# A change to a kernel

A Trainium2 kernel in raw Bass. Each change is traced through the code before it is run; then its result is given, and at the end why.

## The inputs

From the reference program:

~~~python
kernel_name = 'mk_macaron_d2_jaxref_r8_0972d0'
~~~

The reference program's inputs, by name, type and shape:

~~~text
L0_attn_u: float32 [1, 2048, 512]
L0_attn_Lambda_ri: float32 [64, 2]
L0_attn_p_ri: float32 [64, 2]
L0_attn_q_ri: float32 [64, 2]
L0_attn_Vc_ri: float32 [64, 64, 2]
L0_attn_Ct_ri: float32 [1, 64, 2]
L0_attn_Bp: float32 [64, 1]
L0_attn_D: float32 [1]
L0_attn_log_step: float32 [1]
L0_ffn_qweight: int32 [512, 384]
L0_ffn_weight_scale: float32 [512, 1]
L0_ffn_weight_zero_point: float32 [512, 1]
L0_ffn_bias: float32 [512]
L1_attn_Lambda_ri: float32 [64, 2]
L1_attn_p_ri: float32 [64, 2]
L1_attn_q_ri: float32 [64, 2]
L1_attn_Vc_ri: float32 [64, 64, 2]
L1_attn_Ct_ri: float32 [1, 64, 2]
L1_attn_Bp: float32 [64, 1]
L1_attn_D: float32 [1]
L1_attn_log_step: float32 [1]
L1_ffn_W_gate: float32 [1376, 512]
L1_ffn_W_up: float32 [1376, 512]
L1_ffn_W_down: float32 [512, 1376]
~~~

## The kernel

This version passes the check below. Parts that the changes do not touch are left out, as marked.

~~~python
from contextlib import ExitStack
from dataclasses import dataclass
import numpy as np
import concourse.bass as bass
from concourse import mybir
F32 = mybir.dt.float32
F32R = mybir.dt.float32r
I32 = mybir.dt.int32
BF16 = mybir.dt.bfloat16
ALU = mybir.AluOpType
ACT = mybir.ActivationFunctionType
AX = mybir.AxisListType
P = 128
ROWS = 2048
D = 512
F = 1376
NS = 64
EPS = 1e-5
TILES = ROWS // P
KT = D // P
FT = (F + P - 1) // P
CONST_COLUMNS = 5
BLK = 4
STATS_AHEAD, RSTD_AHEAD, NORM_AHEAD, XT_AHEAD, BIAS_AHEAD = 7, 6, 5, 4, 1
LN_SLOTS = 8
SECOND_AT = TILES + 2
XT_SLOTS = 4
EMB_SLOTS = 2
UNITS = 4
UTILES = 8
STEPS = UNITS * FT
PASSES = 2 * FT
WD_RING = 3
HALF_D = D // 2
S4, A22, A11, A12, S2, S1, S3 = range(7)
A21_RAW = S4
RAW_BLOCKS = 4
FIRST_OPERANDS, LAST_OPERANDS = (A11, S3 + 1), (S4, A22 + 1)
# ... lines 39 to 41 left out
READS = 7
HALF = KT // 2
# ... lines 44 to 47 left out
NPLUS = 8 * P
FOLD = NPLUS + 2 * KT
TABCOLS = FOLD + HALF
PARCOLS = BP0 + NS
@dataclass(frozen=True)
class Item:
    kind: str
    layer: int
    tile: int
    number: int
    x_from: tuple
def unit_tile(u, half, r):
    return UTILES * (u % 2) + 2 * r + half
def plan_items():
    items, last, counts = [], {}, {"light": 0, "prep": 0}
    def light(kind, layer, tile):
        n = counts["light"]
        items.append(Item(kind, layer, tile, n, last.get(tile, ("load", 0))))
        last[tile] = ("light", n + 1)
        counts["light"] = n + 1
    def prep(tile):
        items.append(Item("prep", 0, tile, counts["prep"], last[tile]))
        counts["prep"] += 1
    def ffn(u):
        for half in range(2):
            for r in range(BLK):
                last[unit_tile(u, half, r)] = ("ffn", UTILES * u + BLK * half + r + 1)
    for t in range(TILES):
        light("quant", 0, t)
    for t in range(TILES):
        light("conv", 0, t)
    after = {UTILES - 1 + p: (p,) for p in range(UTILES)}
    for t in range(TILES):
        light("quant", 0, t)
        for p in after.get(t, ()):
            prep(p)
    before_units = len(items)
    starts = {0: before_units}
    for t in range(UTILES, TILES):
        prep(t)
    ffn(0)
    starts[1] = len(items)
    for t in range(UTILES):
        light("conv", 1, t)
    for t in range(UTILES):
        prep(t)
    ffn(1)
    starts[2] = len(items)
    for t in range(UTILES, TILES):
        light("conv", 1, t)
    for t in range(UTILES, TILES):
        prep(t)
    starts[3] = len(items)
    return items, before_units, starts
ITEMS, PRE, UNIT_ITEMS = plan_items()
LIGHTS_BEFORE_UNITS = 3 * TILES
EMBEDDED = {0: 0, 1: UTILES, 2: UTILES, 3: 0}
STATS_OF_STEP = {u: {f: [] for f in range(FT)} for u in range(UNITS)}
for _u in range(UNITS - 1):
    for _e in range(EMBEDDED[_u]):
        STATS_OF_STEP[_u][_e].append(UNIT_ITEMS[_u] + _e)
    for _p in range(UTILES):
        _f = 7 + _p // 2 if EMBEDDED[_u] else 1 + _p
        STATS_OF_STEP[_u][_f].append(UNIT_ITEMS[_u] + EMBEDDED[_u] + _p)
PAIR_BEFORE_PASS = {-1: 0, 1: 1, 3: 2, 5: 3}
def pair_items(pair):
    u, s = pair // BLK, pair % BLK
    if u == 0:
        return [n for n in range(PRE) if ITEMS[n].kind == "prep" and ITEMS[n].number // 2 == pair]
    n = UNIT_ITEMS[u - 1] + EMBEDDED[u - 1] + 2 * s
    return [n, n + 1]
def is_light(n):
    return ITEMS[n].kind != "prep"
def tp_bank(n):
    if n < PRE:
        return n % 4
    if is_light(n):
        return 2
    s, i = (ITEMS[n].number % UTILES) // 2, ITEMS[n].number % 2
    return (2 if s % 2 == 0 else 0) + i
def embedded_item(u, e):
    return UNIT_ITEMS[u] + e
def build(nc, x_in, params, qweight, qshift, qrows, qbias, wgu, wdown, cos_in, sin_in, omega_in, table_in, out):
    with ExitStack() as ctx:
        cursor = [(nc.sbuf_base + 255) // 256 * 256]
        def overlay(name, shape, dt, at):
            return nc.alloc_sbuf_tensor_at(name, shape, dt, offset=at)
        def nbytes(shape):
            return (int(np.prod(shape[1:])) * 4 + 31) // 32 * 32
        def sb(name, shape, dt):
            at = cursor[0]
            cursor[0] += nbytes(shape)
            return overlay(name, shape, dt, at), at
        def sem(name):
            return ctx.enter_context(nc.semaphore(name))
        X, _ = sb("x_rows", [P, TILES, D], F32)
# ... lines 144 to 155 left out
        GU, _ = sb("gate_up", [P, 3, D], F32)
        TMP1, tmp1_at = sb("pair_work", [P, 3, D], F32)
        LN, _ = sb("normalised", [P, LN_SLOTS, D], F32)
# ... lines 159 to 170 left out
        saved_w = nc.dram_tensor("saved_weights", (FT, P, 2, 7, 2 * P), F32).ap()
        saved_wd = nc.dram_tensor("saved_down", (FT, P, 2, D), F32).ap()
        m1, u2, u3 = SNAP[:, 0, :], SNAP[:, 1, :], SNAP[:, 2, :]
        g0, u1, g1 = GU[:, 0, :], GU[:, 1, :], GU[:, 2, :]
        XF = [overlay(f"pair_first_{i}", [P, 2, P], F32, at) for i, at in enumerate((snap_at, tmp1_at))]
        XG = [overlay(f"pair_second_{i}", [P, 2, P], F32, at + 1024) for i, at in enumerate((snap_at, tmp1_at))]
        TS = [overlay(f"pair_sums_{i}", [P, 4, 2, P], F32, at + 2048) for i, at in enumerate((snap_at, tmp1_at))]
# ... lines 178 to 187 left out
        def scratch(name, shape, dt=F32):
            t = overlay(name, shape, dt, sc[0])
            sc[0] += nbytes(shape)
            return t
# ... lines 192 to 226 left out
        ONES, HALVES = 0, 1
        front = [ctx.enter_context(nc.psum_tensor(f"front{i}", [P, D], F32)) for i in range(4)]
        acc = [ctx.enter_context(nc.psum_tensor(f"acc{i}", [P, D], F32)) for i in range(BLK)]
        def sum_of(k, product):
            return front[(7 * k + product) % 2]
# ... lines 232 to 245 left out
        setup_dve = sem("setup_dve")
# ... lines 247 to 258 left out
        toeplitz_sum = sem("toeplitz_sum")
        toe_ready = sem("toe_ready")
# ... lines 261 to 273 left out
        norm_done = sem("norm_done")
# ... lines 275 to 302 left out
        pass_done = sem("down_pass_done")
        down_ready = sem("down_ready")
        pair_copied = sem("pair_copied")
        pair_hi = sem("pair_hi")
        pair_step = sem("pair_sums_made")
        pair_lo = sem("pair_lo")
        sums_hi = sem("pair_sums_hi")
        sums_lo = sem("pair_sums_lo")
        block = ctx.enter_context(nc.Block())
        x_v = x_in.rearrange("o (t p) d -> p (o t) d", p=P)
        out_v = out.rearrange("o (t p) d -> p (o t) d", p=P)
        LOADS_OF_X = {**{t: x_first_in[t // 2] for t in range(BLK)}, **{t: x_in_sem[t // BLK] for t in range(BLK, TILES)}}
        QUANTS_BEFORE = {0: 0, 2: TILES}
        def x_tile(t):
            return X[:, t:t + 1, :].rearrange("p o d -> p (o d)")
        def wait_rows(eng, n):
            source, count = ITEMS[n].x_from
            if source == "load":
                eng.wait_ge(LOADS_OF_X[ITEMS[n].tile], 16)
            elif source == "light":
                eng.wait_ge(light_updated, count)
            else:
                eng.wait_ge(ffn_updated, count)
        def wait_pass(eng, q):
            if q % FT == FT - 1:
                eng.wait_ge(down_ready, (q // FT + 1) * BLK)
            else:
                eng.wait_ge(pass_done, q // FT * (FT - 1) + q % FT + 1)
        def xt_buffers(n):
            l = ITEMS[n].number
            if n < PRE:
                return XTh[:, :, l % XT_SLOTS, :], XTl[:, :, l % XT_SLOTS, :], XT_SLOTS
            return XEh[:, :, l % EMB_SLOTS, :], XEl[:, :, l % EMB_SLOTS, :], EMB_SLOTS
        def sum_bank(n):
            l = ITEMS[n].number
            if n >= PRE:
                return front[3]
            return acc[l % 2] if l < TILES else acc[(l + 1) % (BLK - 1)]
        def quant_number(n):
            l = ITEMS[n].number
            return l if l < TILES else l - TILES
        def stats_step(dve, n):
            wait_rows(dve, n)
            if n >= LN_SLOTS:
                dve.wait_ge(norm_done, n - LN_SLOTS + 1)
            nc.vector.bn_stats(bnst[:, n % LN_SLOTS, :], x_tile(ITEMS[n].tile)).then_inc(stats_raw, 1)
        def aggregate_step(dve, n):
            dve.wait_ge(stats_raw, n + 1)
            nc.vector.bn_aggr(mv[:, n % LN_SLOTS, :], bnst[:, n % LN_SLOTS, :]).then_inc(stats_ready, 1)
        def rstd_step(pool, n):
            slot = n % LN_SLOTS
            pool.wait_ge(stats_ready, n + 1)
            nc.gpsimd.tensor_tensor(minus_mean[:, slot, :], mv[:, slot, 0:1], consts[:, 2:3], ALU.mult
                                    ).then_inc(mean_negated, 1)
            nc.gpsimd.tensor_tensor(veps[:, slot, :], mv[:, slot, 1:2], consts[:, 0:1], ALU.add).then_inc(eps_added, 1)
            pool.wait_ge(eps_added, n + 1)
            nc.gpsimd.tensor_tensor(rstd[:, slot, :], veps[:, slot, :], consts[:, 1:2], ALU.pow).then_inc(rstd_made, 1)
            pool.wait_ge(rstd_made, n + 1)
            pool.wait_ge(mean_negated, n + 1)
            nc.gpsimd.tensor_tensor(nmr[:, slot, :], minus_mean[:, slot, :], rstd[:, slot, :], ALU.mult
                                    ).then_inc(rstd_ready, 1)
        def norm_step(act, n):
            slot = n % LN_SLOTS
            if n >= LN_SLOTS:
                act.wait_ge(transposed, n - LN_SLOTS + 1)
            act.wait_ge(rstd_ready, n + 1)
            nc.scalar.activation(LN[:, slot, :], x_tile(ITEMS[n].tile), ACT.Identity, bias=nmr[:, slot, :],
                                 scale=rstd[:, slot, :]).then_inc(norm_done, 1)
        def transpose_step(pe, n):
            pe.wait_ge(norm_done, n + 1)
            o = front[tp_bank(n)]
            for j in range(KT):
                last = nc.tensor.transpose(o[:, j * P:(j + 1) * P], LN[:, n % LN_SLOTS, j * P:(j + 1) * P], ident[:])
            last.then_inc(transposed, 1)
        def bank(n):
            return front[tp_bank(n)][:, :].rearrange("p (j r) -> p j r", j=KT)
        def xt_hi_step(act, n):
            hi, _, slots = xt_buffers(n)
            l = ITEMS[n].number
            if l >= slots:
                act.wait_ge(acc_ready, l - slots + 1)
            act.wait_ge(transposed, n + 1)
            nc.scalar.activation(hi, bank(n), ACT.Copy).then_inc(xt_hi_done, 1)
        def xt_lo_step(dve, n):
            hi, lo, _ = xt_buffers(n)
            dve.wait_ge(xt_hi_done, ITEMS[n].number + 1)
            nc.vector.tensor_tensor(lo, bank(n), hi.bitcast(F32), ALU.subtract).then_inc(xt_ready, 1)
        def update_step(dve, n):
            dve.wait_ge(acc_ready, ITEMS[n].number + 1)
            xt = x_tile(ITEMS[n].tile)
            nc.vector.tensor_tensor(xt, sum_bank(n)[:], xt, ALU.add).then_inc(light_updated, 1)
        def operand(t, first, last, s):
            return t[:, first:last, :, s * P:(s + 1) * P]
        def pair_copies(act, pair):
# ... lines 397 to 399 left out
            if pair >= 2:
                act.wait_ge(pair_step, 4 * (pair - 1))
            if pair >= BLK and s == 0:
                act.wait_ge(front_read, READS * FT * (pair // BLK))
            nc.scalar.activation(XF[w][:], bank(a)[:, 0:2, :], ACT.Copy).then_inc(pair_copied, 1)
# ... lines 405 to 424 left out
        def pair_lows(dve, pair):
            s = pair % BLK
            a, b = pair_items(pair)
            nc.vector.tensor_tensor(operand(OPl, B11, B21 + 1, s), bank(a).rearrange("p (h j) r -> p h j r", h=2),
                                    operand(OPh, B11, B21 + 1, s).bitcast(F32), ALU.subtract).then_inc(pair_lo, 1)
            nc.vector.tensor_tensor(operand(OPl, B22, B22 + 1, s), bank(b)[:, 2:4, :].unsqueeze(1),
                                    operand(OPh, B22, B22 + 1, s).bitcast(F32), ALU.subtract).then_inc(pair_lo, 1)
        def sums_hi_step(act, pair):
            act.wait_ge(pair_step, 4 * pair + 4)
            nc.scalar.activation(operand(OPh, T1, T4N + 1, pair % BLK), TS[pair % 2][:], ACT.Copy).then_inc(sums_hi, 1)
        def sums_lo_step(pool, pair, which):
            s, w = pair % BLK, pair % 2
            pool.wait_ge(sums_hi, pair + 1)
            for i in which:
                nc.gpsimd.tensor_tensor(operand(OPl, T1 + i, T1 + i + 1, s), TS[w][:, i:i + 1, :, :],
                                        operand(OPh, T1 + i, T1 + i + 1, s).bitcast(F32), ALU.subtract
                                        ).then_inc(sums_lo, 1)
        def wait_pair_banks(eng, pair):
            eng.wait_ge(pair_lo, 2 * pair + 2)
        def second_of_pair(n):
            return n < PRE and ITEMS[n].kind == "prep" and ITEMS[n].number % 2 == 1
        HI, LO = 0, 1
        def flat(t, k, part, first, last):
            return t[:, k % 2, part, first:last, :].rearrange("p o c -> p (o c)")
        def weight_hi(act, k, first, last):
            if first == A22:
                act.wait_ge(w_in[k % 2], 16 * (k // 2 + 1))
            else:
                act.wait_ge(w_step, 4 * k + 4)
            nc.scalar.activation(flat(W, k, HI, first, last), flat(Wr, k, LO, first, last), ACT.Copy).then_inc(w_hi, 1)
        def weight_hi_raw(act, k):
            weight_hi(act, k, A22, A12 + 1)
        def weight_hi_sums(act, k):
            weight_hi(act, k, S2, S3 + 1)
            weight_hi(act, k, S4, S4 + 1)
        def raw_block(k, i):
            return flat(Wr, k, LO, i, i + 1)
        def weight_sums_a(dve, k):
            dve.wait_ge(w_in[k % 2], 16 * (k // 2 + 1))
            nc.vector.tensor_tensor(raw_block(k, S1), raw_block(k, A21_RAW), raw_block(k, A22), ALU.add).then_inc(w_step, 1)
            nc.vector.tensor_tensor(raw_block(k, S3), raw_block(k, A11), raw_block(k, A21_RAW), ALU.subtract
                                    ).then_inc(w_step, 1)
        def weight_sums_b(dve, k):
            dve.wait_ge(w_step, 4 * k + 2)
            nc.vector.tensor_tensor(raw_block(k, S2), raw_block(k, S1), raw_block(k, A11), ALU.subtract
                                    ).then_inc(w_step, 1)
            dve.wait_ge(w_step, 4 * k + 3)
            nc.vector.tensor_tensor(raw_block(k, S4), raw_block(k, A12), raw_block(k, S2), ALU.subtract
                                    ).then_inc(w_step, 1)
        def weight_lows(dve, k):
            dve.wait_ge(w_step, 4 * k + 4)
            for i, (first, last) in enumerate(((A22, A12 + 1), (S2, S3 + 1), (S4, S4 + 1))):
                dve.wait_ge(w_hi, 3 * k + i + 1)
                nc.vector.tensor_tensor(flat(W, k, LO, first, last), flat(Wr, k, LO, first, last),
                                        flat(W, k, HI, first, last).bitcast(F32), ALU.subtract).then_inc(w_ready, 1)
        def down_weight_hi(act, q):
            act.wait_ge(wd_in[q % WD_RING], 16 * (q // WD_RING + 1))
            nc.scalar.activation(WD[:, q % WD_RING, HI, :], WDr[:, q % WD_RING, LO, :], ACT.Copy).then_inc(wd_hi, 1)
        def down_weight_lo(pool, q):
            pool.wait_ge(wd_hi, q + 1)
            nc.gpsimd.tensor_tensor(WD[:, q % WD_RING, LO, :], WDr[:, q % WD_RING, LO, :],
                                    WD[:, q % WD_RING, HI, :].bitcast(F32), ALU.subtract).then_inc(wd_ready, 1)
        @block.sync
        def _(sp):
            sp.dma_start(par[:], params).then_inc(params_in, 16)
            def load_first_x(h):
                two = slice(2 * h, 2 * h + 2)
                sp.dma_start(X[:, two, :], x_v[:, two, :]).then_inc(x_first_in[h], 16)
            def load_quantised(j):
                sp.dma_start(qraw[:, j, :], qweight[:, j, :]).then_inc(quant_in[j], 16)
# ... lines 495 to 510 left out
            def load_raw(k):
                if k >= 2:
                    sp.wait_ge(m_ready, 7 * (k - 1))
                    sp.wait_ge(w_saved[k % 2], 16 * (k // 2))
                sp.dma_start(Wr[:, k % 2, LO, 0:RAW_BLOCKS, :].rearrange("p o c -> p (o c)"), wgu[:, k, :]
                             ).then_inc(w_in[k % 2], 16)
            def save_weights(k):
                sp.wait_ge(w_ready, 3 * (k + 1))
                sp.dma_start(saved_w[k].rearrange("p h o c -> p (h o c)"),
                             W[:, k % 2].rearrange("p h o c -> p (h o c)").bitcast(F32)).then_inc(w_saved[k % 2], 16)
            def load_raw_down(q):
                if q >= WD_RING:
                    wait_pass(sp, q - WD_RING)
                    sp.wait_ge(wd_saved[q % WD_RING], 16 * (q // WD_RING))
                sp.dma_start(WDr[:, q % WD_RING, LO, :], wdown[:, q, :]).then_inc(wd_in[q % WD_RING], 16)
            def save_down(q):
                sp.wait_ge(wd_ready, q + 1)
                sp.dma_start(saved_wd[q].rearrange("p h c -> p (h c)"),
                             WD[:, q % WD_RING].rearrange("p h c -> p (h c)").bitcast(F32)).then_inc(wd_saved[q % WD_RING], 16)
            def store(u, half, r0, r1):
                sp.wait_ge(ffn_updated, UTILES * u + BLK * half + r1)
                tiles = slice(unit_tile(u, half, r0), unit_tile(u, half, r1 - 1) + 1, 2)
                sp.dma_start(out_v[:, tiles, :], X[:, tiles, :]).then_inc(stored, 16)
# ... lines 534 to 558 left out
        def _(pool):
            TT = nc.gpsimd.tensor_tensor
# ... lines 561 to 571 left out
            def link(ins):
                chain[0] += 1
                ins.then_inc(setup_pool, 1)
                pool.wait_ge(setup_pool, chain[0])
            def col(c):
                return par[:, c:c + 1]
# ... lines 578 to 586 left out
            def dequant_lo(j):
                pool.wait_ge(dequant_hi, j + 1)
                TT(Ql[:, j, :], wq[:, j, :], Qh[:, j, :].bitcast(F32), ALU.subtract).then_inc(dequant_split, 1)
            rstd_step(pool, 0)
            rstd_step(pool, 1)
            dequant_lo(0)
            rstd_step(pool, 2)
            rstd_step(pool, 3)
            dequant_lo(1)
            for n in range(XT_SLOTS, RSTD_AHEAD):
                rstd_step(pool, n)
            def bias_step(n):
                pool.wait_ge(norm_done, n + 1)
                nc.gpsimd.tensor_tensor(x_tile(ITEMS[n].tile), x_tile(ITEMS[n].tile), biasB[:], ALU.add
                                        ).then_inc(bias_added, 1)
            NUMERATORS_AT = 1
            def numerators():
                pool.wait_ge(b_ready, 1)
                for a, (ur, ui) in enumerate(((CT_R, CT_I), (Q_R, Q_I))):
                    wide = lambda c: col(c).to_broadcast([P, 2])
                    TT(part[:, 0, :], vec[:, 0, :], wide(ur), ALU.mult)
                    TT(part[:, 1, :], vec[:, 1, :], wide(ui), ALU.mult)
                    TT(part[:, 2, :], vec[:, 1, :], wide(ur), ALU.mult)
                    link(TT(part[:, 3, :], vec[:, 0, :], wide(ui), ALU.mult))
                    TT(num_r[:, a, :], part[:, 0, :], part[:, 1, :], ALU.add)
                    link(TT(num_i[:, a, :], part[:, 2, :], part[:, 3, :], ALU.subtract))
                pool.wait_ge(rstd_ready, NUMERATORS_AT + RSTD_AHEAD + 1)
                for layer in range(2):
                    rows = slice(layer * NS, layer * NS + NS)
                    nr = num_r[rows, :, :].rearrange("p a b -> p (a b)")
                    ni = num_i[rows, :, :].rearrange("p a b -> p (a b)")
                    nc.gpsimd.tensor_copy(rhs1[rows, layer, 0:4], nr).then_inc(numer_ready, 1)
                    nc.gpsimd.tensor_copy(rhs1[rows, layer, 4:8], ni).then_inc(numer_ready, 1)
                    nc.gpsimd.tensor_copy(rhs2[rows, layer, 0:4], ni).then_inc(numer_ready, 1)
                    TT(rhs2[rows, layer, 4:8], nr, minus[rows, :].to_broadcast([NS, 4]), ALU.mult
                       ).then_inc(numer_ready, 1)
                    pool.wait_ge(numer_ready, (layer + 1) * 4)
            def invert(c):
                cols = slice(c * P, (c + 1) * P)
                pool.wait_ge(den_recip, c + 1)
                TT(Rr[:, cols], den_r[:, cols], tmp[:, cols], ALU.mult).then_inc(inv_den_ready, 1)
                TT(Ri[:, cols], den_i[:, cols], tmp[:, cols], ALU.mult).then_inc(inv_den_ready, 1)
            pool.wait_ge(bias_ready, 1)
            for n in range(BIAS_AHEAD):
                bias_step(n)
            for n in range(PRE):
                if n + RSTD_AHEAD < PRE:
                    rstd_step(pool, n + RSTD_AHEAD)
                if n + BIAS_AHEAD < PRE and ITEMS[n + BIAS_AHEAD].kind == "quant":
                    bias_step(n + BIAS_AHEAD)
                if n == NUMERATORS_AT:
                    numerators()
                if n == 2:
                    pool.wait_ge(den_squared, 2)
                    TT(mag[:], mag[:], tmp[:], ALU.add).then_inc(mag_ready, 1)
                if n in range(4, 4 + KT):
                    invert(n - 4)
                for later, which in ((3, (0, 1)), (2, (2, 3))):
                    if n + later < PRE and second_of_pair(n + later):
                        sums_lo_step(pool, ITEMS[n + later].number // 2, which)
                if n == PRE - 3:
                    down_weight_lo(pool, 0)
            def load_split(k, operands, product, arrived):
                if k >= STEPS:
                    return
                f, o = k % FT, slice(*operands)
                pool.wait_ge(m_ready, 7 * (k - 2) + product)
                if k - 2 < FT:
                    pool.wait_ge(w_saved[k % 2], 16 * ((k - 2) // 2 + 1))
                if k < 2 * FT:
                    pool.wait_ge(w_saved[f % 2], 16 * (f // 2 + 1))
                nc.gpsimd.dma_start(W[:, k % 2, :, o, :].rearrange("p h o c -> p h (o c)"),
                                 saved_w[f][:, :, o, :].rearrange("p h o c -> p h (o c)")).then_inc(arrived[k % 2], 16)
            def load_down(q):
                if q >= UNITS * PASSES:
                    return
                f = q % FT
                wait_pass(pool, q - WD_RING)
                if q - WD_RING < FT:
                    pool.wait_ge(wd_saved[q % WD_RING], 16 * ((q - WD_RING) // WD_RING + 1))
                if q < 2 * FT:
                    pool.wait_ge(wd_saved[f % WD_RING], 16 * (f // WD_RING + 1))
                nc.gpsimd.dma_start(WD[:, q % WD_RING].rearrange("p h c -> p (h c)"),
                                    saved_wd[f].rearrange("p h c -> p (h c)")).then_inc(wd_split_in[q % WD_RING], 16)
            def second_hidden(k):
                f, u = k % FT, k // FT
                pool.wait_ge(silu_done, 2 * k + 2)
                pool.wait_ge(front_read, READS * k + C22)
                if u:
                    pool.wait_ge(hid_ready, PASSES * (u - 1) + FT + f + 1)
                TT(H1[:, f, :], g1, u1, ALU.mult).then_inc(h1_made, 1)
            for u in range(UNITS):
# ... lines 679 to 693 left out
                for n in STATS_OF_STEP[u][FT - 1]:
                    rstd_step(pool, n)
                for j in range(-1, FT - 1):
                    load_down(PASSES * u + FT + j + WD_RING)
                    if u + 1 < UNITS and 1 <= j <= 2 * BLK:
                        sums_lo_step(pool, BLK * (u + 1) + (j - 1) // 2, (0, 1) if j % 2 else (2, 3))
        @block.scalar
        def _(act):
            def den_scale():
                act.wait_ge(coef_ready, 1)
                act.wait_ge(omega_in_sem, 16)
                nc.scalar.activation(den_r[:], om[:, 0, :], ACT.Copy, scale=small[:, 1:2]).then_inc(den_scaled, 1)
                nc.scalar.activation(den_i[:], om[:, 2, :], ACT.Copy, scale=small[:, 8:9]).then_inc(den_scaled, 1)
            def den_square():
                act.wait_ge(den_ready, 2)
                nc.scalar.activation(mag[:], den_r[:], ACT.Square).then_inc(den_squared, 1)
                nc.scalar.activation(tmp[:], den_i[:], ACT.Square).then_inc(den_squared, 1)
            def toe_round(layer):
                act.wait_ge(toe_ready, layer + 1)
                nc.scalar.activation(TOEh[layer][:], toe[:, layer, :], ACT.Copy).then_inc(toe_hi, 1)
            def dequant_round(j):
                act.wait_ge(dequant_ready, j + 1)
                nc.scalar.activation(Qh[:, j, :], wq[:, j, :], ACT.Copy).then_inc(dequant_hi, 1)
            act.wait_ge(const_ready, CONST_COLUMNS + 2)
            nc.scalar.activation(silu_warm[:], consts[:, 0:1], ACT.Silu)
            norm_step(act, 0)
            norm_step(act, 1)
            for j in range(2):
                dequant_round(j)
                xt_hi_step(act, j)
                norm_step(act, j + 2)
            act.wait_ge(rows_spread, 3)
            nc.scalar.activation(biasB[:], acc[1][:], ACT.Copy).then_inc(bias_ready, 1)
            dequant_round(2)
            dequant_round(3)
            xt_hi_step(act, 2)
            xt_hi_step(act, 3)
            norm_step(act, XT_SLOTS)
            den_scale()
            for n in range(PRE):
                m = n + XT_AHEAD
                if m < PRE and is_light(m):
                    xt_hi_step(act, m)
                elif m < PRE and second_of_pair(m):
                    pair_copies(act, ITEMS[m].number // 2)
                if n + NORM_AHEAD < PRE:
                    norm_step(act, n + NORM_AHEAD)
                if n + 3 < PRE and second_of_pair(n + 3):
                    sums_hi_step(act, ITEMS[n + 3].number // 2)
                if n == 1:
                    den_square()
                if n in (13, SECOND_AT + 6):
                    toe_round(0 if n == 13 else 1)
                if n == PRE - 6:
                    weight_hi_raw(act, 0)
                if n == PRE - 4:
                    weight_hi_sums(act, 0)
                    down_weight_hi(act, 0)
            def snapshot(k):
                act.wait_ge(m_ready, 7 * k + M1)
                nc.scalar.activation(m1, sum_of(k, M1)[:], ACT.Copy).then_inc(snap_done, 1)
            def silu(k, t, read):
                act.wait_ge(front_read, READS * k + read)
                nc.scalar.activation(t, t, ACT.Silu).then_inc(silu_done, 1)
            def hidden_hi(q, src):
                if q >= 2:
                    wait_pass(act, q - 2)
                nc.scalar.activation(Hh[:, q % 2, :], src, ACT.Copy).then_inc(hid_hi, 1)
            def second_hidden_hi(u, j):
                act.wait_ge(h1_made, FT * u + j + 1)
                hidden_hi(PASSES * u + FT + j, H1[:, j, :])
            for u in range(UNITS):
                for f in range(FT):
# ... lines 767 to 771 left out
                    if k + 1 < FT:
                        weight_hi_raw(act, k + 1)
                    for n in STATS_OF_STEP[u].get(f - 1, ()):
                        norm_step(act, n)
                    if k + 1 < FT:
                        weight_hi_sums(act, k + 1)
# ... lines 778 to 796 left out
        def _(dve):
            chain = [0]
            def link(ins):
                chain[0] += 1
                ins.then_inc(setup_dve, 1)
                dve.wait_ge(setup_dve, chain[0])
            V = nc.vector
            def col(c):
                return par[:, c:c + 1]
# ... lines 806 to 814 left out
            def dequantise(j):
                dve.wait_ge(quant_in[j], 16)
                link(V.tensor_scalar(qraw[:, j, :], qraw[:, j, :], qsh[:, 0:1], 63,
                                     ALU.logical_shift_right, ALU.bitwise_and))
                link(V.tensor_tensor(wq[:, j, :], qraw[:, j, :], acc[2][:], ALU.subtract))
                V.tensor_tensor(wq[:, j, :], wq[:, j, :], acc[3][:], ALU.mult).then_inc(dequant_ready, 1)
            def early_stats(n):
                stats_step(dve, n)
                aggregate_step(dve, n)
# ... lines 824 to 844 left out
            def denominators_re():
                dve.wait_ge(den_scaled, 2)
                link(V.scalar_tensor_tensor(out=den_r[:], in0=om[:, 1, :], scalar=nlr, in1=den_r[:],
                                            op0=ALU.mult, op1=ALU.add))
                V.scalar_tensor_tensor(out=den_r[:], in0=om[:, 2, :], scalar=col(LAM_I), in1=den_r[:],
                                       op0=ALU.mult, op1=ALU.add).then_inc(den_ready, 1)
            def denominators_im():
                V.scalar_tensor_tensor(out=den_i[:], in0=om[:, 1, :], scalar=nli, in1=den_i[:],
                                       op0=ALU.mult, op1=ALU.add).then_inc(den_ready, 1)
            def reciprocal(c):
                cols = slice(c * P, (c + 1) * P)
                dve.wait_ge(mag_ready, 1)
                V.reciprocal(tmp[:, cols], mag[:, cols]).then_inc(den_recip, 1)
            def cauchy_sum(a, b, ri):
                return kk[:, :, :, 4 * ri + 2 * a + b]
            plus = [tab[:, NPLUS + ri * KT:NPLUS + (ri + 1) * KT].unsqueeze(2).to_broadcast([P, KT, 2]) for ri in range(2)]
            w = [cm[:, i] for i in range(16)]
            def cmul(o_r, o_i, ar, ai, br, bi):
                V.tensor_tensor(w[12], ar, br, ALU.mult)
                V.tensor_tensor(w[13], ai, bi, ALU.mult)
                V.tensor_tensor(w[14], ar, bi, ALU.mult)
                link(V.tensor_tensor(w[15], ai, br, ALU.mult))
                V.tensor_tensor(o_r, w[12], w[13], ALU.subtract)
                link(V.tensor_tensor(o_i, w[14], w[15], ALU.add))
            def resolvent():
                dve.wait_ge(cauchy_ready, 1)
                dve.wait_ge(tables_in, 16)
                link(V.tensor_copy(kk[:].rearrange("p c l e -> p (c l e)"), acc[2][:, 0:KT * 16]))
                cmul(w[0], w[1], cauchy_sum(1, 1, 0), cauchy_sum(1, 1, 1), plus[0], plus[1])
                link(V.tensor_scalar(w[0], w[0], 1.0, None, ALU.add))
                V.tensor_tensor(w[2], w[0], w[0], ALU.mult)
                link(V.tensor_tensor(w[3], w[1], w[1], ALU.mult))
                link(V.tensor_tensor(w[2], w[2], w[3], ALU.add))
                link(V.reciprocal(w[3], w[2]))
                V.tensor_tensor(w[0], w[0], w[3], ALU.mult)
                link(V.scalar_tensor_tensor(out=w[1], in0=w[1], scalar=-1.0, in1=w[3], op0=ALU.mult, op1=ALU.mult))
            def roots():
                cmul(w[4], w[5], cauchy_sum(0, 1, 0), cauchy_sum(0, 1, 1), cauchy_sum(1, 0, 0), cauchy_sum(1, 0, 1))
                cmul(w[6], w[7], w[4], w[5], plus[0], plus[1])
                cmul(w[8], w[9], w[6], w[7], w[0], w[1])
                V.tensor_tensor(w[10], cauchy_sum(0, 0, 0), w[8], ALU.subtract)
                link(V.tensor_tensor(w[11], cauchy_sum(0, 0, 1), w[9], ALU.subtract))
                V.tensor_scalar(at_r[:], w[10], 2.0 / D, None, ALU.mult)
                link(V.tensor_scalar(at_i[:], w[11], 2.0 / D, None, ALU.mult))
            even, odd = fold[:, 4], fold[:, 5]
            def fold_roots():
                apart = tab[:, FOLD:FOLD + HALF].unsqueeze(2).to_broadcast([P, HALF, 2])
                r, r_, i, i_ = at_r[:, 0:HALF], at_r[:, HALF:KT], at_i[:, 0:HALF], at_i[:, HALF:KT]
                V.tensor_tensor(fold[:, 0], r_, apart, ALU.mult)
                link(V.tensor_tensor(fold[:, 1], i, i_, ALU.subtract))
                V.tensor_tensor(even, r, fold[:, 0], ALU.add)
                V.tensor_tensor(fold[:, 2], fold[:, 1], apart, ALU.mult)
                link(V.tensor_tensor(fold[:, 3], r_, fold[:, 0], ALU.subtract))
                link(V.tensor_tensor(odd, fold[:, 2], fold[:, 3], ALU.add))
            def twist(layer, parts=range(HALF)):
                for c in parts:
# ... lines 901 to 908 left out
                    if c < HALF - 1:
                        link(last)
                    else:
                        last.then_inc(twisted_ready, 1)
            def strip(layer):
                dve.wait_ge(toeplitz_sum, layer + 1)
                link(V.tensor_copy(toe[:, layer, :], acc[2 + layer][:]))
                link(V.tensor_tensor(toe[:, layer, 0:P], toe[:, layer, 0:P], tab[:, CAUSAL:CAUSAL + P], ALU.mult))
                V.scalar_tensor_tensor(out=toe[:, layer, 0:P], in0=tab[:, IDENT:IDENT + P], scalar=col(D_0 + layer),
                                       in1=toe[:, layer, 0:P], op0=ALU.mult, op1=ALU.add).then_inc(toe_ready, 1)
            def strip_lo(layer):
                dve.wait_ge(toe_hi, layer + 1)
                V.tensor_tensor(TOEl[layer][:], toe[:, layer, :], TOEh[layer][:].bitcast(F32),
                                ALU.subtract).then_inc(toe_split, 1)
            for n in range(PRE):
                if n + STATS_AHEAD < PRE:
                    stats_step(dve, n + STATS_AHEAD)
                if ITEMS[n].kind == "quant":
                    dve.wait_ge(bias_added, quant_number(n) + 1)
                if is_light(n):
                    update_step(dve, n)
                m = n + XT_AHEAD
                if m < PRE and is_light(m):
                    xt_lo_step(dve, m)
                elif m < PRE and second_of_pair(m):
                    pair_sums(dve, ITEMS[m].number // 2)
                    pair_lows(dve, ITEMS[m].number // 2)
                if n + STATS_AHEAD < PRE:
                    aggregate_step(dve, n + STATS_AHEAD)
                if n == 0:
                    denominators_re()
                if n == 1:
                    denominators_im()
                if n in range(3, 3 + KT):
# ... lines 943 to 947 left out
                if n == 10:
                    fold_roots()
                    twist(0)
                if n == SECOND_AT:
                    twist(1, (0,))
                if n == SECOND_AT + 2:
                    twist(1, (1,))
                if n in (14, SECOND_AT + 7):
                    strip_lo(0 if n == 14 else 1)
                if n in (13, SECOND_AT + 6):
                    strip(0 if n == 13 else 1)
                if n == PRE - 6:
                    weight_sums_a(dve, 0)
                if n == PRE - 5:
                    weight_sums_b(dve, 0)
                if n == PRE - 3:
                    weight_lows(dve, 0)
            def add(k, product, read, out, other):
                dve.wait_ge(m_ready, 7 * k + product)
                assert read in (C11, U2, T_SUM, U3, C22, C21, C12)
                V.tensor_tensor(out, sum_of(k, product)[:], other, ALU.add).then_inc(front_read, 1)
            def first_gate(k):
                dve.wait_ge(snap_done, k + 1)
                if k:
                    dve.wait_ge(hid_ready, (k - 1) // FT * PASSES + (k - 1) % FT + 1)
                add(k, M2, C11, g0, m1)
            def middle_sums_a(k):
                add(k, M6, U2, u2, m1)
            def middle_sums_b(k):
                dve.wait_ge(front_read, READS * k + U2)
                if k:
                    dve.wait_ge(h1_made, k)
                add(k, M5, T_SUM, g1, u2)
            def middle_sums_c(k):
                add(k, M7, U3, u3, u2)
                dve.wait_ge(front_read, READS * k + T_SUM)
                add(k, M7, C22, u1, g1)
            def first_hidden(k):
                dve.wait_ge(front_read, READS * k + U3)
                add(k, M4, C21, u3, u3)
                dve.wait_ge(front_read, READS * k + C21)
                dve.wait_ge(silu_done, 2 * k + 1)
                V.tensor_tensor(g0, u3, g0, ALU.mult).then_inc(first_made, 1)
            def second_gate(k):
                add(k, M3, C12, g1, g1)
            def hidden_lo(q, src):
                dve.wait_ge(hid_hi, q + 1)
                V.tensor_tensor(Hl[:, q % 2, :], src, Hh[:, q % 2, :].bitcast(F32), ALU.subtract).then_inc(hid_ready, 1)
            def ffn_update(u, half, r):
                dve.wait_ge(down_ready, UTILES * u + BLK * half + r + 1)
                xt = x_tile(unit_tile(u, half, r))
                V.scalar_tensor_tensor(out=xt, in0=acc[r][:], scalar=0.5, in1=xt, op0=ALU.mult, op1=ALU.add
                                       ).then_inc(ffn_updated, 1)
# ... lines 1001 to 1040 left out
        def _(pe):
            T = nc.tensor
            def multiply_zeros(times):
                for _ in range(times):
                    T.matmul(acc[0][:], zeros[:, 0:P], zeros[:, P:P + D], start=True, stop=True)
# ... lines 1046 to 1048 left out
            pe.wait_ge(spread_ready, 2)
            T.matmul(acc[2][:], spread[:, ONES, :], rows[:, 0, :], start=True, stop=True).then_inc(rows_spread, 1)
            T.matmul(acc[3][:], spread[:, HALVES, :], rows[:, 1, :], start=True, stop=True).then_inc(rows_spread, 1)
            pe.wait_ge(ident_in, 16)
            transpose_step(pe, 0)
            transpose_step(pe, 1)
            T.matmul(acc[1][:], spread[:, HALVES, :], rows[:, 2, :], start=True, stop=True).then_inc(rows_spread, 1)
            multiply_zeros(9)
            transpose_step(pe, 2)
            transpose_step(pe, 3)
            multiply_zeros(4)
            def products(n):
                it = ITEMS[n]
                xth, xtl, _ = xt_buffers(n)
                o_all = sum_bank(n)
                for j in range(KT):
                    if it.kind == "quant":
                        wh, wl, lo = Qh[:, j, :], Ql[:, j, :], 0
                        if it.number == 0 and j < HALF:
                            pe.wait_ge(dequant_split, j + 1)
                        if it.number == 0 and j >= HALF:
                            pe.wait_ge(dequant_split_last, j - HALF + 1)
                        if it.number == 1 and j == 0:
                            pe.wait_ge(bias_ready, 1)
                    else:
                        wh, wl, lo = TOEh[it.layer][:, 0:D - j * P], TOEl[it.layer][:, 0:D - j * P], j * P
                    o = o_all[:, lo:D]
                    T.matmul(o, xth[:, j, :], wh, start=(j == 0), stop=False)
                    T.matmul(o, xth[:, j, :], wl, start=False, stop=False)
                    last = T.matmul(o, xtl[:, j, :], wh, start=False, stop=(j == KT - 1))
                last.then_inc(acc_ready, 1)
            def cauchy():
                pe.wait_ge(inv_den_ready, 2 * KT)
                pe.wait_ge(numer_ready, 8)
                for c in range(KT):
                    o = acc[2][:, c * 16:(c + 1) * 16]
                    T.matmul(o, Rr[:, c * P:(c + 1) * P], rhs1[:].rearrange("p l e -> p (l e)"), start=True, stop=False)
                    last = T.matmul(o, Ri[:, c * P:(c + 1) * P], rhs2[:].rearrange("p l e -> p (l e)"),
                                    start=False, stop=True)
                last.then_inc(cauchy_ready, 1)
            def toeplitz(layer):
                pe.wait_ge(twisted_ready, layer + 1)
                pe.wait_ge(waves_in, 32)
                for c in range(HALF):
                    T.matmul(acc[2 + layer][:], A1[:, layer, c, :], cosT[:, c, :], start=(c == 0), stop=False)
                    last = T.matmul(acc[2 + layer][:], A2[:, layer, c, :], sinT[:, c, :], start=False,
                                    stop=(c == HALF - 1))
                last.then_inc(toeplitz_sum, 1)
            for n in range(PRE):
                l = ITEMS[n].number
                if is_light(n):
                    pe.wait_ge(xt_ready, l + 1)
                    if ITEMS[n].kind == "conv":
                        pe.wait_ge(toe_split, ITEMS[n].layer + 1)
                    if 2 <= l < TILES:
                        pe.wait_ge(light_updated, l - 1)
                    if l >= TILES:
                        pe.wait_ge(light_updated, l - 2)
                    products(n)
                else:
                    wait_pair_banks(pe, l // 2)
                if n + XT_AHEAD < PRE:
                    transpose_step(pe, n + XT_AHEAD)
                if n == 8:
                    cauchy()
                if n == 12:
                    toeplitz(0)
                if n == SECOND_AT + 4:
                    toeplitz(1)
            def down(q, rs):
                u, half, f = q // PASSES, q % PASSES // FT, q % FT
                pe.wait_ge(hid_ready, q + 1)
                if q < FT:
                    pe.wait_ge(wd_ready, q + 1)
                else:
                    pe.wait_ge(wd_split_in[q % WD_RING], 16 * ((q - FT) // WD_RING + 1))
                wh, wl = WD[:, q % WD_RING, HI, :], WD[:, q % WD_RING, LO, :]
                for r in rs:
                    if f == 0 and half:
                        pe.wait_ge(ffn_updated, UTILES * u + r + 1)
                    elif f == 0 and u:
                        pe.wait_ge(ffn_updated, UTILES * (u - 1) + BLK + r + 1)
                    elif f == 0:
                        pe.wait_ge(light_updated, LIGHTS_BEFORE_UNITS)
                        pe.wait_ge(toe_ready, 2)
                    hh, hl = Hh[:, q % 2, r * P:(r + 1) * P], Hl[:, q % 2, r * P:(r + 1) * P]
                    T.matmul(acc[r][:], hh, wh, start=(f == 0), stop=False)
                    T.matmul(acc[r][:], hh, wl, start=False, stop=False)
                    last = T.matmul(acc[r][:], hl, wh, start=False, stop=(f == FT - 1))
                    if f == FT - 1:
                        last.then_inc(down_ready, 1)
                if f < FT - 1 and rs[-1] == BLK - 1:
                    last.then_inc(pass_done, 1)
            def embedded_products(n):
                l = ITEMS[n].number
                pe.wait_ge(xt_ready, l + 1)
                pe.wait_ge(toe_split, ITEMS[n].layer + 1)
                if n in UNIT_ITEMS.values():
                    wait_pair_banks(pe, ITEMS[n - 1].number // 2 - 1)
                pe.wait_ge(light_updated, l)
                products(n)
            def embedded_transposes(n):
                if n in UNIT_ITEMS.values():
                    wait_pair_banks(pe, ITEMS[n - 1].number // 2 - 1)
                else:
                    pe.wait_ge(xt_ready, ITEMS[n].number)
                transpose_step(pe, n)
            def pair_transposes(pair):
                u, s = pair // BLK, pair % BLK
                if s == 0:
                    lights = sum(EMBEDDED[v] for v in range(u)) + LIGHTS_BEFORE_UNITS
                    pe.wait_ge(xt_ready, lights)
                    pe.wait_ge(light_updated, lights)
                    if u >= 2 and not EMBEDDED[u - 1]:
                        wait_pair_banks(pe, pair - 2)
                elif s == 1:
                    pe.wait_ge(front_read, READS * FT * u)
                else:
                    wait_pair_banks(pe, pair - 2)
                for n in pair_items(pair):
                    transpose_step(pe, n)
            ALL = list(range(BLK))
            def product(k, which, a, b):
                o = sum_of(k, which)[:]
                for j in range(2):
                    wh, wl = (W[:, k % 2, part, a, j * P:(j + 1) * P] for part in (HI, LO))
                    xh, xl = OPh[:, b, j, :], OPl[:, b, j, :]
                    T.matmul(o, wh, xh, start=(j == 0), stop=False)
                    T.matmul(o, wh, xl, start=False, stop=False)
                    last = T.matmul(o, wl, xh, start=False, stop=(j == 1))
                last.then_inc(m_ready, 1)
            for u in range(UNITS):
                for f in range(FT):
                    k, q = FT * u + f, PASSES * u + f
                    if f == 0:
                        pe.wait_ge(pair_lo, 2 * BLK * (u + 1))
                    if k < FT:
                        pe.wait_ge(w_ready, 3 * k + 1)
# ... lines 1187 to 1227 left out
def constants():
# ... lines 1229 to 1249 left out
    return {
        "cos_in": f(rows(cos)), "sin_in": f(rows(sin)), "omega_in": f(np.stack([1 - wr, 1 + wr, wi])),
        "table_in": f(table), "qshift": np.tile(np.array([0, 6, 0, 0], np.int32), P // 4).reshape(P, 1),
# ... lines 1253 to 1267 left out
    def blocks(w):
        return np.pad(w.T, ((0, 0), (0, pad))).reshape(KT, P, FT, P).transpose(1, 2, 0, 3)
# ... lines 1270 to 1279 left out
_INS = ["x_in", "params", "qweight", "qshift", "qrows", "qbias", "wgu", "wdown", "cos_in", "sin_in", "omega_in",
        "table_in"]
def kernel(**inputs):
    import concourse.bacc as _bacc
    from concourse.bass_utils import run_bass_kernel_spmd as _run
    nc = _bacc.Bacc("TRN2", target_bir_lowering=False, num_devices=1)
    arrays = layout(inputs)
    args = [nc.dram_tensor(n, arrays[n].shape, mybir.dt.from_np(arrays[n].dtype), kind="ExternalInput").ap()
            for n in _INS]
    args.append(nc.dram_tensor("out", (1, ROWS, D), F32, kind="ExternalOutput").ap())
    build(nc, *args)
    r = _run(nc, [arrays], core_ids=[0])
    return r.results[0]["out"]
~~~

## The check

Each version is built for the chip and then run in the instruction-level simulator with its race detector on. The run must end, and the outputs must be finite and agree with the reference within bounds. A version can fail by a data race, a semaphore race, a deadlock, NaN or inf, wrong values, a read of memory that it has not written, or a refusal by the build. The simulator fills memory that was never written with NaN and refuses most reads of bytes that still belong to an earlier tile.

## Change 1, to the kernel above

~~~diff
--- before.py
+++ after.py
@@ -21,7 +21,7 @@
 FT = (F + P - 1) // P
 CONST_COLUMNS = 5
 BLK = 4
-STATS_AHEAD, RSTD_AHEAD, NORM_AHEAD, XT_AHEAD, BIAS_AHEAD = 7, 6, 5, 4, 1
+STATS_AHEAD, RSTD_AHEAD, NORM_AHEAD, XT_AHEAD, BIAS_AHEAD = 8, 7, 6, 4, 2
 LN_SLOTS = 8
 SECOND_AT = TILES + 2
 XT_SLOTS = 4
@@ -74,13 +74,19 @@
                 last[unit_tile(u, half, r)] = ("ffn", UTILES * u + BLK * half + r + 1)
     for t in range(TILES):
         light("quant", 0, t)
-    for t in range(TILES):
+    for t in range(UTILES):
         light("conv", 0, t)
-    after = {UTILES - 1 + p: (p,) for p in range(UTILES)}
-    for t in range(TILES):
+    for t in range(UTILES // 2):
         light("quant", 0, t)
-        for p in after.get(t, ()):
-            prep(p)
+        light("conv", 0, UTILES + t)
+    for step in ("q4 c12 p0 q5 p1 c13", "q6 c14 p2 q7 p3 c15", "q8 q9 p4 q10 p5 q11", "q12 p6 q13 p7 q14 q15"):
+        for word in step.split():
+            if word[0] == "p":
+                prep(int(word[1:]))
+            else:
+                light({"q": "quant", "c": "conv"}[word[0]], 0, int(word[1:]))
+    assert all(i.x_from[0] == "load" or n - next(m for m, o in enumerate(items) if o.kind != "prep"
+               and o.number == i.x_from[1] - 1) >= STATS_AHEAD for n, i in enumerate(items))
     before_units = len(items)
     starts = {0: before_units}
     for t in range(UTILES, TILES):
@@ -118,9 +124,13 @@
     return [n, n + 1]
 def is_light(n):
     return ITEMS[n].kind != "prep"
+FIVE_BANKS_AT = SECOND_AT + 12
+SPARE = 4
 def tp_bank(n):
+    if n < FIVE_BANKS_AT:
+        return n % 4
     if n < PRE:
-        return n % 4
+        return (SPARE, *((FIVE_BANKS_AT + i) % 4 for i in range(4)))[(n - FIVE_BANKS_AT) % 5]
     if is_light(n):
         return 2
     s, i = (ITEMS[n].number % UTILES) // 2, ITEMS[n].number % 2
@@ -312,7 +322,6 @@
         x_v = x_in.rearrange("o (t p) d -> p (o t) d", p=P)
         out_v = out.rearrange("o (t p) d -> p (o t) d", p=P)
         LOADS_OF_X = {**{t: x_first_in[t // 2] for t in range(BLK)}, **{t: x_in_sem[t // BLK] for t in range(BLK, TILES)}}
-        QUANTS_BEFORE = {0: 0, 2: TILES}
         def x_tile(t):
             return X[:, t:t + 1, :].rearrange("p o d -> p (o d)")
         def wait_rows(eng, n):
@@ -339,8 +348,7 @@
                 return front[3]
             return acc[l % 2] if l < TILES else acc[(l + 1) % (BLK - 1)]
         def quant_number(n):
-            l = ITEMS[n].number
-            return l if l < TILES else l - TILES
+            return sum(1 for m in range(n) if ITEMS[m].kind == "quant")
         def stats_step(dve, n):
             wait_rows(dve, n)
             if n >= LN_SLOTS:
@@ -370,12 +378,14 @@
                                  scale=rstd[:, slot, :]).then_inc(norm_done, 1)
         def transpose_step(pe, n):
             pe.wait_ge(norm_done, n + 1)
-            o = front[tp_bank(n)]
+            o = transposed_in(n)
             for j in range(KT):
                 last = nc.tensor.transpose(o[:, j * P:(j + 1) * P], LN[:, n % LN_SLOTS, j * P:(j + 1) * P], ident[:])
             last.then_inc(transposed, 1)
+        def transposed_in(n):
+            return acc[BLK - 1] if tp_bank(n) == SPARE else front[tp_bank(n)]
         def bank(n):
-            return front[tp_bank(n)][:, :].rearrange("p (j r) -> p j r", j=KT)
+            return transposed_in(n)[:, :].rearrange("p (j r) -> p j r", j=KT)
         def xt_hi_step(act, n):
             hi, _, slots = xt_buffers(n)
             l = ITEMS[n].number
@@ -630,10 +640,12 @@
             for n in range(BIAS_AHEAD):
                 bias_step(n)
             for n in range(PRE):
-                if n + RSTD_AHEAD < PRE:
+                if n < TILES and n + RSTD_AHEAD < PRE:
                     rstd_step(pool, n + RSTD_AHEAD)
                 if n + BIAS_AHEAD < PRE and ITEMS[n + BIAS_AHEAD].kind == "quant":
                     bias_step(n + BIAS_AHEAD)
+                if n >= TILES and n + RSTD_AHEAD < PRE:
+                    rstd_step(pool, n + RSTD_AHEAD)
                 if n == NUMERATORS_AT:
                     numerators()
                 if n == 2:
@@ -730,6 +742,8 @@
             xt_hi_step(act, 3)
             norm_step(act, XT_SLOTS)
             den_scale()
+            for n in range(XT_SLOTS + 1, NORM_AHEAD):
+                norm_step(act, n)
             for n in range(PRE):
                 m = n + XT_AHEAD
                 if m < PRE and is_light(m):
@@ -921,12 +935,14 @@
                 V.tensor_tensor(TOEl[layer][:], toe[:, layer, :], TOEh[layer][:].bitcast(F32),
                                 ALU.subtract).then_inc(toe_split, 1)
             for n in range(PRE):
-                if n + STATS_AHEAD < PRE:
+                if n < TILES:
                     stats_step(dve, n + STATS_AHEAD)
                 if ITEMS[n].kind == "quant":
                     dve.wait_ge(bias_added, quant_number(n) + 1)
                 if is_light(n):
                     update_step(dve, n)
+                if n >= TILES and n + STATS_AHEAD < PRE:
+                    stats_step(dve, n + STATS_AHEAD)
                 m = n + XT_AHEAD
                 if m < PRE and is_light(m):
                     xt_lo_step(dve, m)
@@ -1105,8 +1121,11 @@
                     if l >= TILES:
                         pe.wait_ge(light_updated, l - 2)
                     products(n)
-                else:
-                    wait_pair_banks(pe, l // 2)
+                user = n if n + XT_AHEAD < FIVE_BANKS_AT else n - 1
+                if n + XT_AHEAD == FIVE_BANKS_AT:
+                    pe.wait_ge(toe_ready, 2)
+                if not is_light(user):
+                    wait_pair_banks(pe, ITEMS[user].number // 2)
                 if n + XT_AHEAD < PRE:
                     transpose_step(pe, n + XT_AHEAD)
                 if n == 8:
@@ -1131,6 +1150,7 @@
                     elif f == 0:
                         pe.wait_ge(light_updated, LIGHTS_BEFORE_UNITS)
                         pe.wait_ge(toe_ready, 2)
+                        pe.wait_ge(pair_lo, 2 * BLK)
                     hh, hl = Hh[:, q % 2, r * P:(r + 1) * P], Hl[:, q % 2, r * P:(r + 1) * P]
                     T.matmul(acc[r][:], hh, wh, start=(f == 0), stop=False)
                     T.matmul(acc[r][:], hh, wl, start=False, stop=False)
~~~

### Trace

1. Hunks in order.
 - Lookaheads: stats 8, rstd 7, norm 6, bias 2. LN_SLOTS stays 8.
 - `plan_items`: conv, quant and prep of layer 0 interleave, with an assert on distance.
 - `tp_bank`: from item 30 a five-bank rotation, SPARE = `acc[3]`.
 - `QUANTS_BEFORE` removed; `quant_number` counts quants.
 - `transpose_step` and `bank` go through `transposed_in`.
 - Pool: `bias_step` precedes `rstd_step` from n = 16.
 - ACT: norm 5 is added before the loop.
 - DVE: stats move behind the update from n = 16.
 - PE: bank waits use `user`, plus a `toe_ready` wait; `down` gains a `pair_lo` wait.

2. Plan by hand. Items 0-15 are q0..q15, 16-23 are c0..c7, 24-31 are q0 c8 q1 c9 q2 c10 q3 c11. Then 32 q4, 33 c12, 34 p0, 35 q5, 36 p1, 37 c13, 38 q6, 39 c14, 40 p2, 41 q7, 42 p3, 43 c15, 44 q8, 45 q9, 46 p4, 47 q10, 48 p5, 49 q11, 50 q12, 51 p6, 52 q13, 53 p7, 54 q14, 55 q15. PRE = 56, lights = 48 = `LIGHTS_BEFORE_UNITS`. Each tile gets quant, conv, quant, and tiles 0-7 their prep, in the old order per tile.

3. Does the assert hold? Smallest distance: q0 at 24 from c0 at 16 = 8. Others: q1 26-17 = 9, p0 34-24 = 10, p1 36-26 = 10, p2 40-28 = 12, p7 53-41 = 12, q15 55-43 = 12. It holds.

4. Do stats read X before its update? For n < 16 the target n+8 is at most 23, whose producer is 16 items back. At n = 16, `update_step(16)` precedes `stats_step(24)`, whose `wait_rows` asks `light_updated` 17; this iteration supplies it. In the old position it would have deadlocked; the moved call closes it. Item 34 at n = 26 needs count 25, met.

5. Slot reuse with eight ahead: `stats_step(n+8)` waits `norm_done` n+1, so norm n has read rstd and nmr of that slot. Norm n itself waited `rstd_ready`, so Pool has read mv. bnst was read by the aggregation of n, whose completion lies behind the same chain. `norm_step(m)` waits `transposed` m-7 before overwriting LN. ACT reaches norm n in its iteration n-6, so the wait is met.

6. Prologue. Pool runs `range(XT_SLOTS, RSTD_AHEAD)`: rstd 4, 5, 6; ACT norms 0-4, then after `den_scale` norm 5, then norm 6 at n = 0. No gap. Pool at n = 0 makes rstd 7, at n = 1 rstd 8. `numerators` waits `rstd_ready` 1+7+1 = 9, exactly that. Rstd 8 needs stats 8 from DVE iteration 0, which needs bias 0 (given before the loop), the products of item 0, and `den_scaled` only after its aggregation. No cycle. The early DVE stats are in omitted lines; whether they run to STATS_AHEAD cannot be seen.

7. Steady cycle. Pool n: rstd n+7 needs DVE n-1. DVE n-1 needs bias n-1 (Pool n-3), products n-1, and xt_hi n+3 (ACT n-1, behind PE n-1's transpose). ACT n-1 also makes norm n+5 from rstd of Pool n-2. Every edge goes backward. From n = 16 bias n+2 waits norm n+2, made at ACT n-4. Closed.

8. `quant_number`: bias steps run in quant item order. Item 24 is the 17th quant, so its count is 16 and it waits for 17. Item 26 waits 18. Every quant gets exactly one bias step, since 0 and 1 precede the loop and n+2 covers the rest.

9. Bank rotation. Items 26-29 use front 2, 3, 0, 1. Item 30 is SPARE, 31 front 2, 32 front 3, 33 front 0, 34 front 1, 35 SPARE, ... 55 SPARE. The previous user of item n+4's bank is n-1 from item 31 on. If n-1 is light, PE waited `xt_ready` for it in iteration n-1. If it is prep, `wait_pair_banks` on `user` covers it: n = 35 (p0), 37 (p1), 41 (p2), 43 (p3), and so on. Below item 30 the user is n, always light there.

10. Can those pair waits deadlock? p0 is transposed at PE 30, p1 at PE 32. DVE 32 and ACT 32 handle pair 0 (m = 36). PE first waits on it at n = 35. Pair 1: p3 transposed at PE 38, DVE 38, PE waits at 41. Pair 3: p7 transposed at PE 49, DVE 49, PE waits at 52. All forward. The bodies of `pair_copies` and `pair_sums` are partly omitted; pair seconds stand at 36, 42, 48, 53, so spacing is no tighter than the former four.

11. Is `acc[3]` free at item 30? Light sums use `acc[(l+1) % 3]` from l = 16, so banks 0-2 only. `toeplitz(1)` writes `acc[3]` at PE 22 and `strip(1)` reads it at DVE 24. PE n = 26 waits `toe_ready` 2 before transposing item 30, and DVE 24 needs nothing from PE beyond transpose 28 at PE 24. Ordered, without a cycle.

12. Does `down` overwrite SPARE early? SPARE holds items 30, 35, 40, 45, 50, 55. Item 40 is prep p2, so `pair_lo` 8 covers it; the lights are covered by `light_updated` 48, whose update depends on the products after xt_lo. `start=(f == 0)` clears the written-bits. The Trainium skill's PSUM page says a transpose and a matmul with first_mm may follow one another in a bank when nothing accumulates across. Front banks 0 and 1 are protected by `pair_lo` 8 at f = 0 and by `xt_ready` at PE 54.

13. XT buffers and sums go by light number, which keeps item order: item 35 is l = 34, item 55 is l = 47. `xt_hi_step` waits `acc_ready` l-3; `products` wait `light_updated` l-2 for a rotation of three. These hold for any placement of preps.

14. Preps for units: item 56 (tile 8) has x_from q8, l = 40, count 41, long met. `pair_items` finds preps by number, still 0-7.

15. Layer 0 convs now end at item 43 instead of 31, and pair 0 begins at 32. Could an overlay of the layer 0 Toeplitz operands, or of the pair operands, be reused on an old count? Overlay addresses and some sync loads lie in omitted lines. The printed twist, strip and toe_round steps all end by n = 25, ahead of the pairs. Nothing printed shows a conflict. `QUANTS_BEFORE` has no printed reader.

16. Weighing. No printed line yields a fault. The riskiest new access is the item 30 transpose into `acc[3]`, closed by `pe.wait_ge(toe_ready, 2)`; next the stats at distance 8, closed by their move behind the update. Residual risk sits in the omitted overlays and early stats. The forecast is a pass.

Verdict before the run: it passes the check (chance of passing: 82 in 100).

### Result

The version passed the check. It also gave the right result on a Trainium2 chip.

## Why change 1 passed

A near version failed with a data race:

~~~text
PsumBankConflict: PSUM bank conflict (core 0): PE WRITE(acc3) and the earlier DVE READ(acc3) both use PSUM bank 7, partitions 0-31, and nothing orders them: the earlier instruction is DVE instruction #209 and engine PE is only synchronized with DVE instructions through #201.
Prior Instruction I-3435 : DVE TensorCopy wait:S[toeplitz_sum]>=2 out=[dt.float32@toeplitz_f32_122_set+512:[[1024, 128], [1, 512]]] in=[dt.float32@acc3_set:[[512, 128], [1, 512]]]  update:S[setup_dve]++1
[cut]
~~~

From that version to this one:

~~~diff
--- before.py
+++ after.py
@@ -1123,4 +1123,6 @@
                     products(n)
                 user = n if n + XT_AHEAD < FIVE_BANKS_AT else n - 1
+                if n + XT_AHEAD == FIVE_BANKS_AT:
+                    pe.wait_ge(toe_ready, 2)
                 if not is_light(user):
                     wait_pair_banks(pe, ITEMS[user].number // 2)
~~~

The change lends `acc[BLK - 1]`, which is `acc[3]`, to transposed tiles from item 30 (`FIVE_BANKS_AT` = 18 + 12). PE writes it first in iteration 26. The bank's last earlier user is the second Toeplitz strip: `toeplitz(1)` writes it at PE 22, and `strip(1)` copies it out at DVE 24.

PE's other waits in iteration 26 reach only earlier DVE work. `xt_ready` 27 comes from DVE 22, `light_updated` 24 from DVE 23, and `norm_done` 31 goes back through ACT 24 and Pool 23 to the statistics of DVE 22. None covers the copy. `pe.wait_ge(toe_ready, 2)` does, because `strip(1)` increments `toe_ready` after that copy.

The near version lacked exactly this wait. Its message names a PE write and a DVE read of `acc3` in PSUM bank 7, with the TensorCopy waiting on `toeplitz_sum>=2`; PE was synchronised through DVE #201 while the copy is #209. The PE instruction is cut from the message; the transpose of item 30 is likely.

The rule is in the message, and the Trainium skill's PSUM page agrees: two engines on one bank and quadrant need a semaphore between them. Later reuse of `acc[3]` is held by `xt_ready`, the pair waits, and in `down` by `light_updated` 48 and the new `pair_lo` 8; removing those was not run.

The trace in hindsight. The forecast was right. Step 11 decided it: it asked whether `acc[3]` is free at item 30, placed `strip(1)` at DVE 24 and the write at PE 26, and closed on `toe_ready` 2. It did not show that the other waits stop at DVE 23; the near version's run supplies that.

Step 12 misattributes: "says a transpose and a matmul with first_mm may follow one another". The page speaks of four transposes packed into one bank; the matmul case follows from its first_mm rule.

Steps 6, 10 and 15 left the early statistics, the pair bodies and the overlays open as unprinted; the pass settles these for the simulator, and the chip run gave the right result.

To carry over. When a rotation gains a PSUM bank that setup code used before, find the last read of the old contents on each other engine, and check that the first new write waits for that read and not merely for neighbouring work.
